# A change to a kernel

A Trainium2 kernel in raw Bass. Each change is traced through the code before it is run; then its result is given, and at the end why.

## The inputs

From the reference program:

~~~python
kernel_name = 'mk_decoder_preln_d1_seqx_r8_5b6403'
~~~

The reference program's inputs, by name, type and shape:

~~~text
x: float32 [32, 128, 128]
ctx_1024: float32 [32, 77, 128]
L0_attn_Wq: float32 [128, 128]
L0_attn_bq: float32 [128]
L0_attn_Wk: float32 [128, 128]
L0_attn_bk: float32 [128]
L0_attn_Wv: float32 [128, 128]
L0_attn_bv: float32 [128]
L0_attn_Wp: float32 [128, 128]
L0_attn_bp: float32 [128]
L0_xattn_Wq: float32 [128, 128]
L0_xattn_bq: float32 [128]
L0_xattn_Wk: float32 [128, 128]
L0_xattn_bk: float32 [128]
L0_xattn_Wv: float32 [128, 128]
L0_xattn_bv: float32 [128]
L0_xattn_Wo: float32 [128, 128]
L0_xattn_bo: float32 [128]
L0_ffn_Wg: float32 [128, 8]
L0_ffn_bg: float32 [8]
L0_ffn_W1: float32 [8, 128, 512]
L0_ffn_b1: float32 [8, 512]
L0_ffn_W2: float32 [8, 512, 128]
L0_ffn_b2: float32 [8, 128]
L0_ffn_gamma: float32 [128]
L0_ffn_beta: float32 [128]
~~~

## The kernel

This version passes the check below. Parts that the changes do not touch are left out, as marked.

~~~python
import concourse.bass as bass
from concourse import mybir
from contextlib import ExitStack
F32 = mybir.dt.float32
F16 = mybir.dt.float16
BF16 = mybir.dt.bfloat16
I32 = mybir.dt.int32
U32 = mybir.dt.uint32
ALU = mybir.AluOpType
ACT = mybir.ActivationFunctionType
AX = mybir.AxisListType
P = 128
SEQS, L, D, LC = 32, 128, 128, 77
H, HD = 16, 8
GS = 4
NG = SEQS // GS
TOK = GS * L
CTOK = GS * LC
NJ, NB = 4, 4
# ... lines 20 to 23 left out
E, HID = 8, 512
NTOK = SEQS * L
TOPK = 2
HC = HID // P
REGION = NTOK + P
ROUND = 8
NT = -(-((NTOK * TOPK) // P + E - 1) // ROUND) * ROUND
PAYW = D + 2
SPARE = E * REGION
YROWS = TOPK * NTOK
# ... lines 34 to 40 left out
EARLY = 5
BETA = 3
NA = ((EARLY + 1) * TOK * TOPK - E * (P - 1)) // P // ROUND * ROUND
class Step:
    def __init__(self, at, slot, cross):
        self.at, self.slot, self.cross = at, slot, cross
        self.seq = slot - LAG if cross else slot
# ... lines 48 to 61 left out
def plan():
# ... lines 63 to 67 left out
    for g in range(NG):
        own = SELF_STEP[g * GS + GS - 1]
        if g >= 2:
            free = SELF_STEP[(g - 2) * GS + GS - 1]
            made = free if g >= 4 else free - 5 + g
            xnt = made - 1 if g >= 4 else made
# ... lines 74 to 102 left out
        last = CROSS_STEP[g * GS + GS - 1]
# ... lines 104 to 141 left out
def decoder_layer(nc, x, ctx_t, w_self, b_self, bp, w_cross, b_cross, bo, wg, bg, w1, b1, w2, b2,
# ... lines 143 to 145 left out
    with stack:
        def sb(name, shape, dt=F32):
            return stack.enter_context(nc.sbuf_tensor(name, shape, dt))
        def pb(name, shape, dt=F32):
            return stack.enter_context(nc.psum_tensor(name, shape, dt))
        def sem(name):
            return stack.enter_context(nc.semaphore(name))
        x_rows = x.rearrange("(g i) l d -> l g i d", i=GS)
        out_rows = out.rearrange("s l d -> l s d")
        routed = nc.dram_tensor("routed", (SPARE + P, PAYW), F32, kind="Internal").ap()
        expert_out = nc.dram_tensor("expert_out", (YROWS + P, D), F32, kind="Internal").ap()
        def parts_in_dram(name, width):
            return nc.dram_tensor(name, (2, P, width), F16, kind="Internal").ap()
# ... lines 159 to 171 left out
        idf = sb("idf", [P, P])
# ... lines 173 to 176 left out
        three_ones = sb("three_ones", [P, P], BF16)
# ... lines 178 to 190 left out
        xnt = sb("xnt", [P, TOK])
# ... lines 192 to 198 left out
        va = sb("va", [P, 2, GS * H * VW + VG])
# ... lines 200 to 208 left out
        x2t = sb("x2t", [P, TOK])
# ... lines 210 to 218 left out
        x2all = sb("x2all", [P, SEQS * D])
        raw = x2all[:, 0:12 * D].rearrange("p (k d) -> p k d", d=D)
        wraw, wraw2, bprow, borow, bvb = raw[:, 0:4, :], raw[:, 4:6, :], raw[:, 6, :], raw[:, 7, :], raw[:, 8:10, :]
        cfull = raw[:, 10:12, :]
        xn3all = sb("xn3all", [P, SEQS * D])
        xn3t = sb("xn3t", [P, TOK])
        pay = sb("pay", [P, 2, GS, TOPK, PAYW])
        lg = sb("lg", [P, GS, E])
        top = sb("top", [P, GS, 8])
        topi = sb("topi", [P, GS, 8], U32)
        topf = sb("topf", [P, GS, TOPK])
        hot = sb("hot", [P, GS, TOPK, E])
        hotb = sb("hotb", [P, GS, E], BF16)
        gap = sb("gap", [P, GS])
        gexp = sb("gexp", [P, GS])
# ... lines 234 to 238 left out
        slot = sb("slot", [P, GS, E])
        picked = sb("picked", [P, GS, TOPK, E])
        destf = sb("destf", [P, GS, TOPK])
        dest = sb("dest", [P, 2, GS, TOPK], I32)
# ... lines 243 to 249 stand in the diff
        countsi = sb("countsi", [1, E], I32)
        tiles = sb("tiles", [1, 3, E])
        taken = sb("taken", [1, 2, E + 1])
        ones8 = sb("ones8", [1, E])
        tab = sb("tab", [1, 4, NT], I32)
        va_all = va[:, :, :].rearrange("p n c -> p (n c)")
# ... lines 256 to 271 stand in the diff
        CHUNKS = SEQS // FC
        CHUNK = TOPK * FC * D
        y2 = [room[:, at * CHUNK:(at + 1) * CHUNK].rearrange("p (k n) -> p k n", k=TOPK)
              for room, at in ((va2_all, 0), (va2_all, 1), (va2_all, 2), (va2_all, 3),
                               (qs_all, 0), (qs_all, 1), (ks_all, 0), (ks_all, 1))]
        halff = sb("halff", [P, SEQS])
        gammar = sb("gammar", [P, D])
        betar = sb("betar", [P, D])
        S = [pb(f"S{i}", [P, 512]) for i in range(2)]
        ST = [pb(f"ST{i}", [P, 512]) for i in range(2)]
        AV = pb("AV", [P, 512])
        SM = pb("SM", [P, 512])
        W = [pb(f"W{i}", [P, 512]) for i in range(2)]
        BANKS = W + ST
        SUM = (S[0], S[1], ST[0], ST[1])
        SUMS, MAXT = AV[:, 0:2 * L], AV[:, 2 * L:2 * L + 64].bitcast(BF16)
        PROJ, TURNED, ROWS = SM[:, 0:D], SM[:, 0:2 * L], SM[:, 0:L]
# ... lines 289 to 291 left out
        s_later = sem("s_later")
# ... lines 293 to 331 left out
        s_gap = sem("s_gap")
        s_gexp = sem("s_gexp")
# ... lines 334 to 353 left out
        def wait_scattered(eng, g, seqs=range(GS)):
            for i in seqs:
                eng.wait_ge(s_scat[g % 2][i], 16 * TOPK * (g // 2 + 1))
        def wait_alone(eng, s, value):
            eng.compute_val(value)
# ... lines 359 to 365 stand in the diff
                    turn((i - 1) // ROUND, (i - 1) % ROUND + 1, lambda k: True)
                between(i)
            eng.wait_ge(s_tab, 2)
            with eng.Fori(NA // ROUND - 1, NT // ROUND - 1) as m:
                for c in range(1, ROUND + 1):
                    turn(m, c, lambda k: True)
            for c in range(1, ROUND + 1):
                turn(NT // ROUND - 1, c, lambda k, c=c: NT - ROUND + c + k < NT)
        ON_POOL = (1, 3)
        LAST = CHUNKS - 1
        def times_gamma(eng, first, seqs, s):
            r3 = xn3all[:, first * D:(first + seqs) * D].rearrange("p (s d) -> p s d", d=D)
            eng.tensor_tensor(r3, r3, gammar[:, :].unsqueeze(1).to_broadcast([P, seqs, D]), ALU.mult).then_inc(s, 1)
# ... lines 379 to 381 left out
        s_fill = sem("s_fill")
        s_tabs = sem("s_tabs")
        s_tab = sem("s_tab")
        s_xr = [sem(f"s_xr{i}") for i in range(ROUND)]
        s_xp = sem("s_xp")
        s_xt = sem("s_xt")
# ... lines 388 to 394 stand in the diff
        s_xb2 = sem("s_xb2")
        s_y2 = [[sem(f"s_y2{k}{i}") for i in range(CHUNKS)] for k in range(TOPK)]
        FIRST_Y2 = 2
        def load_y2(eng, n, k):
            r0 = k * NTOK + n * FC * L
# ... lines 400 to 412 left out
        FIRST = (
            (idf[:, :], ident), (wraw, w_self[:, 0:4, :]), (wself[:, :, :], w_self[:, 4:6, :]), (bself[:, :], b_self), (cosb[:, :], cos_t),
            (sinb[:, :], sin_t),
        ) + tuple((bqk[32 * b:32 * b + 32, :], by_row(b_self, 5, b)) for b in range(NB))
        CONSTS = (
            (idb[:, :], ident_bf), (wraw2, w_cross[:, 0:2, :]), (wcross[:, :, :], w_cross[:, 2:4, :]),
            (bcross[:, :], b_cross), (bprow, bp.partition_broadcast(P)), (borow, bo.partition_broadcast(P)),
        ) + tuple((bqk2[32 * b:32 * b + 32, :], by_row(b_cross, 3, b)) for b in range(NB)) + tuple(
            (onesr[32 * j:32 * j + 32, :, :], ones_rows[32 * j:32 * j + 32, j, :, :]) for j in range(NJ))
# ... lines 422 to 432 stand in the diff
            sp.dma_start(xin[:, 0, :, :], x_rows[:, 0, :, :]).then_inc(s_x[0], 16)
            for dst, src in FIRST:
                sp.dma_start(dst, src).then_inc(s_first, 16)
# ... lines 436 to 440 left out
            def weights(e):
                at = slice(e * HID, (e + 1) * HID)
                sp.dma_start(w1s[:, at], w1[e, :, :]).then_inc(s_wts, 16)
                sp.dma_start(w2s[:, at].rearrange("p (c d) -> p c d", d=D),
# ... lines 445 to 455 left out
            def spread(name, dram, rows, g, first, last):
# ... lines 457 to 460 left out
                for c in range(4):
                    h = c // 2 if first else c % 2
                    sp.dma_start(rows[c::4, :, :], dram[h].rearrange("(b i) n -> i b n", b=NB)).then_inc(s_rep[name], 16)
# ... lines 464 to 497 left out
            for dst, src in LATER:
                sp.dma_start(dst, src).then_inc(s_later, 16)
            for n in range(NS):
# ... lines 501 to 515 left out
                for g in jobs_at(n, "load_ctx"):
                    if g < NG:
# ... lines 518 to 525 left out
            sp.dma_start(routed[SPARE:SPARE + P, :], filler[:, :]).then_inc(s_fill, 16)
            for g in (EARLY - 1, EARLY):
                wait_scattered(sp, g)
            sp.wait_ge(s_tab, 1)
# ... lines 530 to 549 stand in the diff
                wait_scattered(sp, g)
            sp.wait_ge(s_tab, 2)
            with sp.Fori(NA // ROUND, NT // ROUND) as m:
                load_next(m)
            for k in range(4):
                sp.wait_ge(s_sc[k], 16 * NT // 4)
            for n in range(CHUNKS):
                for k in range(TOPK):
                    if not (k and n < FIRST_Y2):
                        load_y2(sp, n, k)
            def store(first, seqs):
                sp.dma_start(out_rows[:, first:first + seqs, :],
                             x2all[:, first * D:(first + seqs) * D].rearrange("p (s d) -> p s d", d=D)).then_inc(s_out, 16)
# ... lines 563 to 571 left out
        def _(pe):
            mm = nc.tensor.matmul
            tr = nc.tensor.transpose
            pe.wait_ge(s_ready, 1)
            pe.wait_ge(s_first, 16 * len(FIRST))
            def heads_of(st, j, b):
                rows = slice(32 * j, 32 * j + 32)
# ... lines 579 to 597 left out
            def shifted(st, m, beside):
# ... lines 599 to 605 left out
                def part(j, b):
                    rows = slice(32 * j, 32 * j + 32)
                    return rows, ST[j % 2][0:st.keys, b * L:(b + 1) * L]
                pair = (2 * m, 2 * m + 1)
                for b in range(NB):
                    for j in pair:
                        rows, o = part(j, b)
# ... lines 613 to 615 left out
                    for j in pair:
                        rows, o = part(j, b)
# ... lines 618 to 643 left out
            def maxima_turned(st):
                pe.wait_ge(s_max, NJ * st.at + NJ)
                tr(MAXT, nmp[:, st.at % 2, :, :].rearrange("p j c -> p (j c)"), idb[:, :]).then_inc(s_maxt, 1)
# ... lines 647 to 653 left out
            def rows_turned(st):
                pe.wait_ge(s_onorm, st.at + 1)
                tr(ROWS, onorm[:, :, :].rearrange("p h c -> p (h c)"), idf[:, :]).then_inc(s_rows, 1)
            def projected(st):
# ... lines 658 to 662 left out
                mm(PROJ, three_ones[0:96, :], c3[0:96, int(st.cross), :], start=False, stop=True).then_inc(s_proj, 1)
            def work(name, g):
# ... lines 665 to 702 left out
                elif name == "log":
                    fb, fc = item("x3t", g)
                    pe.wait_ge(s_wf[fb], fc)
                    if g == 0:
                        pe.wait_ge(s_later, 16 * len(LATER))
                    for i in range(GS):
                        last = mm(w[:, i * E:(i + 1) * E], xn3t[:, i * L:(i + 1) * L], wgs[:, :], start=True, stop=True)
                elif name == "cnt":
                    pe.wait_ge(s_seen, min(g + 2, NG))
# ... lines 712 to 754 left out
            for name, g in FIRST_ITEMS:
                work(name, g)
            pe.wait_ge(s_const, 16 * len(CONSTS))
            pe.wait_ge(s_bvb, 2)
            mm(S[0][:, 0:D], bvb[:, 0, :], wself[:, 1, :], start=True, stop=True).then_inc(s_cbp, 1)
            mm(S[1][:, 0:D], bvb[:, 1, :], wcross[:, 1, :], start=True, stop=True).then_inc(s_cbp, 1)
# ... lines 761 to 775 left out
                pe.wait_ge(s_wf[bank], (len(ITEM_NO) + 1 - bank) // 2)
            pe.wait_ge(s_tab, 1)
            pe.wait_ge(s_wts, 16 * 2 * E)
# ... lines 779 to 830 stand in the diff
            def tokens_of(n):
                if n >= 4:
                    pe.wait_ge(s_norm, (n - 3) * FC)
                mm(SUM[n % 4][:, :], idf[:, :], xn3all[:, n * FC * D:(n + 1) * FC * D], start=True, stop=False)
            for n in range(4):
                tokens_of(n)
            pe.wait_ge(s_yw, NT)
            dense(20, W[0][:, :])
            for n in range(CHUNKS):
                for k in range(TOPK):
                    pe.wait_ge(s_y2[k][n], 16)
                    last = mm(SUM[n % 4][:, :], idf[:, :], y2[n][:, k, :], start=False, stop=(k == TOPK - 1))
# ... lines 843 to 846 left out
        def _(act):
            act.wait_ge(s_ready, 1)
            act.activation(gexp[:, :], half[:, :], ACT.Copy)
# ... lines 850 to 874 left out
            def work(name, g):
                bank, c = item(name, g)
                w = BANKS[bank]
                if name in ("q", "rq", "k", "rk", "log", "pos", "cnt"):
                    return
                act.wait_ge(s_w[bank], c)
                if name == "xnt":
                    move(xnt[:, :], w[:, :], s_wf[bank])
                elif name == "v":
                    move(va[:, g % 2, VG:].rearrange("p (n c) -> p n c", c=VW)[:, :, 0:HD],
                         w[:, :].rearrange("p (n c) -> p n c", c=HD), s_wf[bank])
                elif name == "k2":
                    if g:
                        act.wait_ge(s_park["k2"], 16 * g)
                    act.activation(k2part[:, 0, :], w[:, 0:CTOK], ACT.Identity, bias=bqk2[:, 1:2]).then_inc(s_k2hi, 1)
                elif name == "v2":
                    if g == 0:
                        act.wait_ge(s_set2, 4)
                    move(va2[0:LC, g % 2, VG:].rearrange("p (n c) -> p n c", c=VW)[:, :, 0:HD],
                         w[0:LC, :].rearrange("p (n c) -> p n c", c=HD), s_wf[bank])
                elif name == "x2t":
                    move(x2t[:, :], w[:, :], s_wf[bank])
                elif name == "q2":
                    if g:
                        act.wait_ge(s_park["q2"], 16 * g)
                    act.activation(q2part[:, 0, :], w[:, :], ACT.Identity, bias=bqk2[:, 0:1]).then_inc(s_q2hi, 1)
                elif name == "x3t":
                    move(xn3t[:, :], w[:, :], s_wf[bank])
                    act.activation(pay[:, g % 2, :, 1, 0:D], pay[:, g % 2, :, 0, 0:D], ACT.Copy).then_inc(s_copy, 1)
            def gate(g):
                act.wait_ge(s_gap, g + 1)
                act.activation(gexp[:, :], gap[:, :], ACT.Exp).then_inc(s_gexp, 1)
# ... lines 907 to 926 left out
            def background(st, j):
                for name, g in items_at(st, j):
                    work(name, g)
# ... lines 930 to 933 left out
            for name, g in FIRST_ITEMS:
                if name == "v":
                    act.wait_ge(s_set, SET_STEPS)
                work(name, g)
# ... lines 938 to 948 left out
            act.activation(ve1[:, :], half[:, :], ACT.Gelu)
            act.wait_ge(s_tab, 1)
            def turn(m, c, has):
                if has(1):
# ... lines 953 to 971 stand in the diff
            for n in range(FIRST_Y2):
                load_y2(act, n, 1)
            for i in range(SEQS):
# ... lines 975 to 977 left out
                act.activation(xn3all[:, i * D:(i + 1) * D], r, ACT.Identity,
                               bias=rsf[:, 1, i:i + 1], scale=rsf[:, 0, i:i + 1]).then_inc(s_norm, 1)
        @block.vector
        def _(dve):
            V = nc.vector
            dve.wait_ge(s_ready, 1)
            def bias_rows():
                dve.wait_ge(s_const, 16 * len(CONSTS))
                V.tensor_scalar(bvb[:, 0, :], idf[:, :], 0.0, bself[:, 4:5], ALU.mult, ALU.add).then_inc(s_bvb, 1)
                V.tensor_scalar(bvb[:, 1, :], idf[:, :], 0.0, bcross[:, 2:3], ALU.mult, ALU.add).then_inc(s_bvb, 1)
# ... lines 988 to 994 left out
                V.tensor_tensor(cfull[:, 0, :], S[0][:, 0:D], bprow, ALU.add).then_inc(s_cb, 1)
                V.tensor_tensor(cfull[:, 1, :], S[1][:, 0:D], borow, ALU.add).then_inc(s_cb, 1)
# ... lines 997 to 1012 left out
            def normed_group(g):
                dve.wait_ge(s_nrm1, g * 2 + 2)
                for i in range(GS):
                    V.tensor_scalar(xn1[:, i, :], xin[:, g % XB, i, :], mv1[:, i, 0:1], rs1[:, i:i + 1],
                                    ALU.subtract, ALU.mult).then_inc(s_xn1, 1)
            def maxima(st, p):
# ... lines 1019 to 1021 left out
                V.tensor_reduce(nmp[:, st.at % 2, row_tile(p), 0:NB], S[p % 2][:, 0:NB * st.keys].rearrange("p (b k) -> p b k", b=NB),
                                AX.X, ALU.max, negate=True).then_inc(s_max, 1)
            def norm_rows(st):
# ... lines 1025 to 1030 left out
                V.tensor_tensor(onorm[:, :, :], o[:, :, 0:HD],
                                rden[:, :].unsqueeze(2).to_broadcast([P, H, HD]), ALU.mult).then_inc(s_onorm, 1)
            def row_of(st):
                return x2all[:, st.seq * D:(st.seq + 1) * D] if st.cross else x1[:, st.seq % RING, :]
# ... lines 1035 to 1040 stand in the diff
                    more = xin[:, st.group % XB, st.i, :]
                V.tensor_tensor(row_of(st), PROJ, more, ALU.add).then_inc(s_res, 1)
            def residual_statistics(st):
                n = st.at
# ... lines 1045 to 1050 left out
            def work(name, g):
                bank, c = item(name, g)
                w = BANKS[bank]
                w3 = w[:, :].rearrange("p (i l) -> p i l", i=GS)
                if name in ("q", "rq", "k", "rk"):
                    n = ("q", "rq", "k", "rk").index(name)
                    table, to = (sinb, rb) if n % 2 else (cosb, ra)
                    dve.wait_ge(s_w[bank], c)
                    if n % 2 == 0 and g:
                        dve.wait_ge(s_parts, 2 * (g - 1) + n // 2 + 1)
                    V.scalar_tensor_tensor(
                        to[:, n // 2, :].rearrange("p (i l) -> p i l", i=GS), w3, bqk[:, n:n + 1],
                        table[:, :].unsqueeze(1).to_broadcast([P, GS, L]), ALU.add, ALU.mult).then_inc(s_wf[bank], 1)
                elif name == "k2":
                    dve.wait_ge(s_k2hi, g + 1)
                    V.scalar_tensor_tensor(k2part[:, 1, :], w[:, 0:CTOK], bqk2[:, 1:2], k2part[:, 0, :],
                                           ALU.add, ALU.subtract).then_inc(s_wf[bank], 1)
                elif name == "q2":
                    dve.wait_ge(s_q2hi, g + 1)
                    V.scalar_tensor_tensor(q2part[:, 1, :], w[:, :], bqk2[:, 0:1], q2part[:, 0, :],
                                           ALU.add, ALU.subtract).then_inc(s_wf[bank], 1)
                elif name == "log":
                    choose(g, w, bank, c)
                elif name == "pos":
                    place(g, w, bank, c)
                elif name == "cnt":
                    dve.wait_ge(s_w[bank], c)
                    V.tensor_copy(counts[:, :], w[0:1, 0:E]).then_inc(s_wf[bank], 1)
                    dve.wait_ge(s_wf[bank], c)
# ... lines 1080 to 1086 left out
            def choose(g, w, bank, c):
                dve.wait_ge(s_w[bank], c)
                V.tensor_tensor(lg[:, :, :], w[:, 0:GS * E].rearrange("p (i e) -> p i e", e=E),
                                bgrow[:, :].unsqueeze(1).to_broadcast([P, GS, E]), ALU.add).then_inc(s_wf[bank], 1)
# ... lines 1091 to 1095 left out
            def mark(g):
# ... lines 1097 to 1102 left out
                V.tensor_tensor(hotb[:, :, :], hot[:, :, 0, :], hot[:, :, 1, :], ALU.add).then_inc(s_hot, 1)
                V.tensor_tensor(gap[:, :], top[:, :, 1], top[:, :, 0], ALU.subtract).then_inc(s_gap, 1)
            PLACE = 4
            def place(g, w, bank, c):
# ... lines 1107 to 1115 left out
                dve.wait_ge(s_gexp, g + 1)
                did(V.tensor_scalar(gden[:, :], gexp[:, :], 1.0, None, ALU.add))
                did(V.reciprocal(own[:, :, 0, D], gden[:, :]))
                V.tensor_tensor(own[:, :, 1, D], gexp[:, :], own[:, :, 0, D], ALU.mult).then_inc(s_rowid, 1)
                V.tensor_copy(own[:, :, :, D + 1].bitcast(I32), rowid[:, g * GS:(g + 1) * GS, :]).then_inc(s_rowid, 1)
                dve.wait_ge(s_w[bank], c)
                V.tensor_tensor(slot[:, :, :], w[:, 0:GS * E].rearrange("p (i e) -> p i e", e=E),
                                ebaser.unsqueeze(1).to_broadcast([P, GS, E]), ALU.add).then_inc(s_wf[bank], 1)
# ... lines 1124 to 1140 left out
            def entries(at, n):
                did(V.tensor_scalar(tabf[:, 0, at:at + n], tabf[:, 2, at:at + n], float(HID), None, ALU.mult))
                did(V.tensor_scalar(tabf[:, 3, at:at + n], tabf[:, 2, at:at + n], float(D), None, ALU.mult))
                did(V.tensor_scalar(tabf[:, 2, at:at + n], tabf[:, 2, at:at + n], float(HC), None, ALU.mult))
                V.tensor_copy(tab[:, :, at:at + n], tabf[:, :, at:at + n]).then_inc(s_tab, 1)
            def whole_tiles():
                dve.wait_ge(s_edges, 16)
                did(V.tensor_scalar(counts[:, :], counts[:, :], 0.5 - P, None, ALU.add))
                did(V.memset(ones8[:, :], 1.0))
                did(V.memset(taken[:, :, :], 0.0))
            def count_tiles():
                did(V.tensor_tensor(over[:, :, :], counts[:, :].unsqueeze(2).to_broadcast([1, E, SEQS]),
                                    edges[:, 0:SEQS].unsqueeze(1).to_broadcast([1, E, SEQS]), ALU.is_gt))
                did(V.tensor_reduce(tiles[:, 0, :], over[:, :, :], AX.X, ALU.add))
            def take_tiles():
                did(V.tensor_tensor_scan(tiles[:, 1, :], ones8[:, :], tiles[:, 0, :], 0.0, ALU.mult, ALU.add))
                did(V.tensor_scalar(taken[:, 0, 1:E + 1], tiles[:, 1, :], float(NA), None, ALU.min))
                did(V.tensor_tensor(taken[:, 1, 0:E], taken[:, 0, 1:E + 1], taken[:, 0, 0:E], ALU.subtract))
                did(V.tensor_scalar(tiles[:, 2, :], tiles[:, 0, :], -float(P), float(REGION), ALU.mult, ALU.add))
            def first_owners():
                at_least(tiles[:, 1, :], tiles[:, 2, :], NA)
            def first_sums():
                did(V.tensor_reduce(tabf[:, 2, 0:NA], isof[:, 0, 0:NA, :], AX.X, ALU.add))
                did(V.tensor_reduce(tabf[:, 1, 0:NA], isof[:, 1, 0:NA, :], AX.X, ALU.add))
            def first_entries():
                did(V.tensor_scalar(tabf[:, 0, 0:NA], number[:, 0:NA], float(P), None, ALU.mult))
# ... lines 1167 to 1192 stand in the diff
                entries(NA, NB_)
            def step(st):
                after, before, last = near(st, AHEAD), near(st, -1), near(st, -2)
                if after:
# ... lines 1197 to 1237 left out
            for name, g in FIRST_ITEMS:
                if (name, g) == ("xnt", 1):
                    statistics(1)
                    normed_group(1)
                work(name, g)
# ... lines 1243 to 1253 left out
            experts = {}
            def expert_of(m, c):
                if c not in experts:
                    experts[c] = dve.value_load(tab[0:1, 3, bass.ds(m * ROUND + c, 1)], min_val=0, max_val=(E - 1) * D)
                return experts[c]
            def turn(m, c, has):
                if c == 1:
                    experts.clear()
# ... lines 1262 to 1310 stand in the diff
                for i in range(FC):
                    V.bn_stats(stf[:, n * FC + i, :], SUM[n % 4][:, i * D:(i + 1) * D]).then_inc(s_rawf, 1)
                dve.wait_ge(s_rawf, (n + 1) * FC)
                for i in range(n * FC, (n + 1) * FC):
                    V.bn_aggr(mvf[:, i, :], stf[:, i, :]).then_inc(s_stf, 1)
                dve.wait_ge(s_stf, (n + 1) * FC)
                V.tensor_scalar(nmf[:, n * FC:(n + 1) * FC], mvf[:, n * FC:(n + 1) * FC, 0], -1.0, None, ALU.mult).then_inc(s_nmean, 1)
            gammas = 0
            def part_out(n, first, seqs):
# ... lines 1320 to 1328 left out
                if n < BETA:
                    dve.wait_ge(s_xb, n + 1)
                else:
                    dve.wait_ge(s_xb2, n - BETA + 1)
                V.tensor_tensor(x2all[:, at], xn3all[:, at], x2all[:, at], ALU.add).then_inc(s_fin, 1)
# ... lines 1334 to 1345 left out
        def _(pool):
            G = nc.gpsimd
            G.memset(half[:, :], -0.5).then_inc(s_ready, 1)
            pool.wait_ge(s_ready, 1)
            def set_up():
                G.memset(va[:, :, :], 0.0).then_inc(s_set, 1)
                G.memset(minus1[:, :], -1.0).then_inc(s_set, 1)
                G.memset(halff[:, :], -0.5).then_inc(s_set, 1)
                G.memset(nmp[:, :, :, :], 0.0).then_inc(s_set, 1)
                G.memset(three_ones[:, :], 0.0).then_inc(s_set, 1)
                pool.wait_ge(s_set, 5)
                for k in range(3):
                    G.memset(three_ones[32 * k:32 * k + 1, :], 1.0).then_inc(s_set, 1)
                    pool.wait_ge(s_set, 6 + k)
                G.memset(va[:, :, VG:].rearrange("p r (n c) -> p r n c", c=VW)[:, :, :, HD], 1.0).then_inc(s_set, 1)
# ... lines 1361 to 1366 stand in the diff
                pool.wait_ge(s_none, 4)
                G.tensor_copy(seenb[:, :], seen[:, :]).then_inc(s_seen, 1)
            def set_up_values(k):
                G.memset(va2[:, k, :], 0.0).then_inc(s_set2, 1)
                pool.wait_ge(s_set2, 2 * k + 1)
                G.memset(va2[:, k, VG:].rearrange("p (n c) -> p n c", c=VW)[:, :, HD], 1.0).then_inc(s_set2, 1)
            def norm_group(g):
                pool.wait_ge(s_st1, g * GS + GS)
                G.tensor_scalar(ve1[:, :], mv1[:, :, 1], EPS, None, ALU.add).then_inc(s_nrm1, 1)
                pool.wait_ge(s_nrm1, g * 2 + 1)
                G.tensor_tensor(rs1[:, :], ve1[:, :], half[:, :], ALU.pow).then_inc(s_nrm1, 1)
            def turned(g, k):
                for name in (("q", "rq"), ("k", "rk"))[k]:
                    bank, c = item(name, g)
                    pool.wait_ge(s_wf[bank], c)
                G.tensor_tensor(ra[:, k, :], ra[:, k, :], rb[:, k, :], ALU.add).then_inc(s_sum, 1)
# ... lines 1383 to 1388 stand in the diff
                pool.wait_ge(s_x1, n + 1)
                G.tensor_scalar(ve2[:, :], var, EPS, None, ALU.add).then_inc(s_nrm2, 1)
                pool.wait_ge(s_nrm2, 2 * n + 1)
                G.tensor_tensor(rs2[:, :], ve2[:, :], half[:, 0:1], ALU.pow).then_inc(s_nrm2, 1)
                pool.wait_ge(s_nrm2, 2 * n + 2)
                if not st.cross:
                    G.tensor_scalar(xn2[:, st.seq % (2 * GS), :], x1[:, st.seq % RING, :], mean, rs2[:, :],
                                    ALU.subtract, ALU.mult).then_inc(s_xn2, 1)
                else:
# ... lines 1398 to 1404 left out
                    G.tensor_scalar(pay[:, st.group % 2, st.i, 0, 0:D], x2all[:, st.seq * D:(st.seq + 1) * D], mean, rs2[:, :],
                                    ALU.subtract, ALU.mult).then_inc(s_xn2, 1)
            def count(g):
                bank, c = item("pos", g)
                pool.wait_ge(s_wf[bank], c)
                G.tensor_tensor(gsum[:, :, :], hotb[:, 0:2, :], hotb[:, 2:4, :], ALU.add).then_inc(s_counted, 1)
                for k in range(2):
                    pool.wait_ge(s_counted, 3 * g + k + 1)
                    G.tensor_tensor(seen[:, :], seen[:, :], gsum[:, k, :], ALU.add).then_inc(s_counted, 1)
                pool.wait_ge(s_counted, 3 * g + 3)
                G.tensor_copy(seenb[:, :], seen[:, :]).then_inc(s_seen, 1)
            def scatter(g, i, k):
                pool.wait_ge(s_pay, g + 1)
                pool.wait_ge(s_rowid, 2 * g + 2)
                pool.wait_ge(s_copy, g + 1)
                pool.indirect_dma_start(
                    out=routed, out_offset=bass.IndirectOffsetOnAxis(ap=dest[:, g % 2, i, k:k + 1].bitcast(U32), axis=0),
                    in_=pay[:, g % 2, i, k, :], in_offset=None, bounds_check=SPARE - 1, oob_is_err=False).then_inc(s_scat[g % 2][i], 16)
            def scatters(n, place):
                for g, i, k in jobs_at(n, ("scatter", place)):
                    scatter(g, i, k)
            def add_beta(g):
                if g == 0:
                    pool.wait_ge(s_later, 16 * len(LATER))
                at = slice(g * GS * D, (g + 1) * GS * D)
                r = x2all[:, at].rearrange("p (s d) -> p s d", d=D)
                G.tensor_tensor(r, r, betar[:, :].unsqueeze(1).to_broadcast([P, GS, D]), ALU.add).then_inc(s_xb, 1)
            def step(st):
# ... lines 1433 to 1438 left out
                for g, k in jobs_at(n, "low"):
                    low_part(g, k)
                scatters(n, 1)
                if n in (1, 2):
# ... lines 1443 to 1448 stand in the diff
                    count(g)
                for g in jobs_at(n, "beta"):
                    add_beta(g)
                if n >= LATE:
# ... lines 1453 to 1462 left out
                turned(1, k)
                low_part(1, k)
            norm_group(2)
# ... lines 1466 to 1490 stand in the diff
                pool.wait_ge(s_nmean, n + 1)
                G.tensor_scalar(rsf[:, 1, at], mvf[:, at, 1], EPS, None, ALU.add).then_inc(s_rsf, 1)
                pool.wait_ge(s_rsf, 2 * n + 1)
                G.tensor_tensor(rsf[:, 0, at], rsf[:, 1, at], halff[:, at], ALU.pow).then_inc(s_rsf, 1)
                pool.wait_ge(s_rsf, 2 * n + 2)
                G.tensor_tensor(rsf[:, 1, at], nmf[:, at], rsf[:, 0, at], ALU.mult).then_inc(s_rsfm, 1)
            for n in range(CHUNKS + 1):
                if n < CHUNKS:
                    inverse_deviations(n)
                if n - 1 in ON_POOL:
                    pool.wait_ge(s_norm, n * FC)
                    times_gamma(G, (n - 1) * FC, FC, s_gam[1])
ARRAYS = ("x", "ctx_t", "w_self", "b_self", "bp", "w_cross", "b_cross", "bo", "wg", "bg", "w1", "b1", "w2", "b2",
          "gamma", "beta", "cos_t", "sin_t", "sel_q", "sel_k", "ones_rows", "ident", "ident_bf", "upper", "ebase",
          "row_id", "tile_edge", "fill")
def layout(inputs):
# ... lines 1507 to 1510 left out
    a = {"x": g["x"], "ctx_t": np.ascontiguousarray(g["ctx_1024"].transpose(2, 0, 1).reshape(D, SEQS * LC))}
# ... lines 1512 to 1540 left out
    rows = np.zeros((P, NJ, NB, P), bf16)
# ... lines 1542 to 1566 left out
~~~

## The check

Each version is built for the chip and then run in the instruction-level simulator with its race detector on. The run must end, and the outputs must be finite and agree with the reference within bounds. A version can fail by a data race, a semaphore race, a deadlock, NaN or inf, wrong values, a read of memory that it has not written, or a refusal by the build. The simulator fills memory that was never written with NaN and refuses most reads of bytes that still belong to an earlier tile. The race detector takes semaphore waits and drains, with what follows from them, as order. Queue order serves between TensorE's matmuls and transposes, except in the row-tile case below; on another engine it does not order a compute instruction's write after an earlier compute instruction's read, whatever the distance. It also counts as data races, when nothing orders them, two engines on one PSUM bank and 32-partition quadrant, reads included; two matmuls from different row tiles of one tiling mode into one bank and quadrant; and two Pool instructions in which different Q7 cores both read or both write the same 16 partitions, the cores being counted from each operand's start partition. A wait on an engine's compute instruction covers its earlier compute instructions. Most reads of SBUF or PSUM bytes last written under another tensor's name are refused, padding included.

## Change 1, to the kernel above

~~~diff
--- before.py
+++ after.py
@@ -243,7 +243,10 @@
         w1s = sb("w1s", [P, E * HID])
         w2s = sb("w2s", [P, E * HID])
         b1s = sb("b1s", [P, E * HC])
-        b2row = sb("b2row", [P, E * D])
+        b2c = sb("b2c", [P, E * D], BF16)
+        b2row, b2gone = x2all[:, 24 * D:24 * D + E * D], x2all[:, 16 * D:16 * D + E * D]
+        below = sb("below", [P, 1])
+        euler = sb("euler", [P, GS])
         edges = sb("edges", [1, SEQS + NT])
         filler = sb("filler", [P, PAYW])
         counts = sb("counts", [1, E])
@@ -256,16 +259,14 @@
         va2_all = va2[:, :, :].rearrange("p n c -> p (n c)")
         xr = ks_all[:, 0:ROUND * PAYW].rearrange("p (r c) -> p r c", c=PAYW)
         w1c = va_all[:, 0:2 * HID].rearrange("p (k n) -> p k n", k=2)
-        ht = va_all[:, 2 * HID:4 * HID].rearrange("p (k q n) -> p k q n", k=2, q=HC)
-        xt = va_all[:, 4 * HID:4 * HID + 2 * P].rearrange("p (k n) -> p k n", k=2)
-        ys = va_all[:, 4 * HID + 2 * P:4 * HID + 4 * P].rearrange("p (k n) -> p k n", k=2)
-        yw = va_all[:, 4 * HID + 4 * P:4 * HID + 8 * P].rearrange("p (k n) -> p k n", k=4)
-        rest = va_all[:, 4 * HID + 8 * P:]
-        stf = rest[:, 0:6 * SEQS].rearrange("p (s c) -> p s c", c=6)
-        mvf = rest[:, 6 * SEQS:8 * SEQS].rearrange("p (s c) -> p s c", c=2)
-        rsf = rest[:, 8 * SEQS:10 * SEQS].rearrange("p (k s) -> p k s", k=2)
-        nmf = rest[:, 10 * SEQS:11 * SEQS]
-        tabf = rest[0:1, 11 * SEQS:11 * SEQS + 4 * NT].rearrange("p (k n) -> p k n", k=4)
+        ht = va_all[:, 2 * HID:6 * HID].rearrange("p (k q n) -> p k q n", k=4, q=HC)
+        xt = va_all[:, 6 * HID:6 * HID + 4 * P].rearrange("p (k n) -> p k n", k=4)
+        yw = va_all[:, 6 * HID + 4 * P:6 * HID + 8 * P].rearrange("p (k n) -> p k n", k=4)
+        stf = xnt[:, 0:6 * SEQS].rearrange("p (s c) -> p s c", c=6)
+        mvf = xnt[:, 6 * SEQS:8 * SEQS].rearrange("p (s c) -> p s c", c=2)
+        rsf = xnt[:, 8 * SEQS:10 * SEQS].rearrange("p (k s) -> p k s", k=2)
+        nmf = xnt[:, 10 * SEQS:11 * SEQS]
+        tabf = x2t[0:1, 0:4 * NT].rearrange("p (k n) -> p k n", k=4)
         isof = qs_all[0:1, 0:2 * NT * E].rearrange("p (k n e) -> p k n e", k=2, e=E)
         over = qs_all[0:1, 2 * NT * E:2 * NT * E + E * SEQS].rearrange("p (e n) -> p e n", e=E)
         FC = 4
@@ -359,7 +360,7 @@
             eng.wait_ge(s_ready, 1)
             eng.wait_ge(s, value)
         def expert_turns(eng, turn, between):
-            for i in range(-2, NA - ROUND + 1):
+            for i in range(-3, NA - ROUND + 1):
                 if i <= ROUND:
                     turn(0, i, lambda k, i=i: i + k >= 0)
                 else:
@@ -388,7 +389,8 @@
         s_h = sem("s_h")
         s_gelu = sem("s_gelu")
         s_y = sem("s_y")
-        s_ys = sem("s_ys")
+        s_b2c = sem("s_b2c")
+        s_w1c = sem("s_w1c")
         s_yw = sem("s_yw")
         s_sc = [sem(f"s_sc{i}") for i in range(4)]
         s_xb = sem("s_xb")
@@ -422,11 +424,12 @@
         LATER = (
             (upperb[:, :], upper), (etab[:, :, :], ebase), (wgs[:, :], wg), (rowid[:, :, :], row_id),
             (bgrow[:, :], bg.partition_broadcast(P)), (b1s[:, :], b1),
-            (b2row[:, :], b2.rearrange("e d -> (e d)").partition_broadcast(P)),
+            (b2row, b2.rearrange("e d -> (e d)").partition_broadcast(P)),
             (gammar[:, :], gamma.partition_broadcast(P)), (betar[:, :], beta.partition_broadcast(P)),
         )
         SET_STEPS = 9
         C3 = 9
+        B2C = 8
         block = stack.enter_context(nc.Block())
         @block.sync
         def _(sp):
@@ -530,20 +533,22 @@
             def load(m, c):
                 row = sp.value_load(tab[0:1, 1, bass.ds(m * ROUND + c, 1)], min_val=0, max_val=SPARE)
                 sp.dma_start(xr[:, c, :], routed[bass.ds(row, P), :]).then_inc(s_xr[c], 16)
-            def load_next(m):
+            def load_next(m, behind=None):
                 for c in range(ROUND):
                     sp.wait_ge(s_sc[c % 4], m * 32 - 16 + 16 * (c // 4))
                     load(m, c)
+                    if behind:
+                        behind(c)
+            def end_region(e):
+                n = sp.value_load(countsi[0:1, e:e + 1], min_val=0, max_val=NTOK)
+                sp.dma_start(routed[bass.ds(n + e * REGION, P), :], filler[:, :]).then_inc(s_fill, 16)
             for c in range(ROUND):
                 load(0, c)
             keep(NG - 1)
             load_next(1)
             load_next(2)
             sp.wait_ge(s_cnti, 1)
-            for e in range(E):
-                c = sp.value_load(countsi[0:1, e:e + 1], min_val=0, max_val=NTOK)
-                sp.dma_start(routed[bass.ds(c + e * REGION, P), :], filler[:, :]).then_inc(s_fill, 16)
-            load_next(3)
+            load_next(3, end_region)
             load_next(4)
             sp.wait_ge(s_fill, 16 * (E + 1))
             for g in (NG - 2, NG - 1):
@@ -779,52 +784,62 @@
             experts = {}
             def expert_of(m, c):
                 if c not in experts:
-                    experts[c] = pe.value_load(tab[0:1, 0, bass.ds(m * ROUND + c, 1)], min_val=0, max_val=(E - 1) * HID)
+                    experts[c] = (
+                        pe.value_load(tab[0:1, 0, bass.ds(m * ROUND + c, 1)], min_val=0, max_val=(E - 1) * HID),
+                        pe.value_load(tab[0:1, 3, bass.ds(m * ROUND + c, 1)], min_val=0, max_val=(E - 1) * D))
                 return experts[c]
             def turn(m, c, has):
                 if c == 1:
                     experts.clear()
-                e = expert_of(m, c) if has(0) else None
-                if has(2):
-                    n, k, r = m * ROUND + c + 2, (c + 2) % 2, (c + 2) % ROUND
-                    pe.wait_ge(s_xr[r], (m + (c + 2) // ROUND) * 16 + 16)
-                    tr(W[k][:, 0:P], xr[:, r, 0:D], idf[:, :]).then_inc(s_xp, 1)
                 if has(1):
                     n, k = m * ROUND + c + 1, (c + 1) % 2
                     pe.wait_ge(s_xt, n + 1)
+                    pe.wait_ge(s_w1c, n + 1)
+                    if has(-1):
+                        pe.wait_ge(s_gelu, n - 1)
                     for q in range(HC):
-                        last = mm(S[k][:, q * P:(q + 1) * P], w1c[:, k, q * P:(q + 1) * P], xt[:, k, :],
+                        last = mm(S[k][:, q * P:(q + 1) * P], w1c[:, k, q * P:(q + 1) * P], xt[:, (c + 1) % 4, :],
                                   start=True, stop=True)
                     last.then_inc(s_h, 1)
-                    if c + 1 <= ROUND:
-                        expert_of(m, c + 1)
-                if has(0):
-                    n, k = m * ROUND + c, c % 2
-                    if not has(1) and has(-2):
-                        pe.wait_ge(s_ys, n - 1)
+                if has(3):
+                    n, k, r = m * ROUND + c + 3, (c + 3) % 2, (c + 3) % ROUND
+                    pe.wait_ge(s_xr[r], (m + (c + 3) // ROUND) * 16 + 16)
+                    if has(1):
+                        pe.wait_ge(s_xt, n - 1)
+                    tr(W[k][:, 0:P], xr[:, r, 0:D], idf[:, :]).then_inc(s_xp, 1)
+                if has(-1):
+                    n, k = m * ROUND + c - 1, (c - 1) % 2
+                    e, e2 = expert_of(m, c - 1)
+                    if c < ROUND:
+                        expert_of(m, c)
                     pe.wait_ge(s_gelu, n + 1)
                     if isinstance(m, int) and n == 0:
                         pe.wait_ge(s_ot, NS)
                     if isinstance(m, int) and n == 1:
                         pe.wait_ge(s_res, NS)
+                    if has(-3):
+                        pe.wait_ge(s_yw, n - 1)
+                    o = (AV, SM)[k][:, 0:D]
+                    mm(o, three_ones[0:96, :], b2c[0:96, bass.ds(e2, D)], start=True, stop=False)
                     for q in range(HC):
-                        last = mm((AV, SM)[k][:, 0:D], ht[:, k, q, :], w2s[:, bass.ds(e + q * D, D)],
-                                  start=(q == 0), stop=(q == HC - 1))
+                        last = mm(o, ht[:, (c - 1) % 4, q, :], w2s[:, bass.ds(e + q * D, D)],
+                                  start=False, stop=(q == HC - 1))
                     last.then_inc(s_y, 1)
             def between(i):
-                if i == -2:
+                if i == -3:
                     sums_turned(STEPS[-1])
                 if i == -1:
                     rows_turned(STEPS[-1])
                 if i == 0:
                     projected(STEPS[-1])
+                if i == 4:
+                    work("x3t", NG - 1)
                 if i == 5:
-                    work("x3t", NG - 1)
-                if i == 7:
                     work("log", NG - 1)
-                if i == 10:
+                if i == 9:
                     work("pos", NG - 1)
                     work("cnt", NG - 1)
+            pe.wait_ge(s_b2c, B2C)
             expert_turns(pe, turn, between)
             for k in range(2):
                 pe.wait_ge(s_keep[k], 16 * NG // 2)
@@ -953,19 +968,17 @@
                     n, k = m * ROUND + c + 1, (c + 1) % 2
                     b = act.value_load(tab[0:1, 2, bass.ds(n, 1)], min_val=0, max_val=(E - 1) * HC)
                     act.wait_ge(s_h, n + 1)
-                    if has(-1):
-                        act.wait_ge(s_y, n - 1)
+                    if has(-3):
+                        act.wait_ge(s_y, n - 3)
                     for q in range(HC):
-                        last = act.activation(ht[:, k, q, :], S[k][:, q * P:(q + 1) * P], ACT.Gelu,
+                        last = act.activation(ht[:, (c + 1) % 4, q, :], S[k][:, q * P:(q + 1) * P], ACT.Gelu,
                                               bias=b1s[:, bass.ds(b + q, 1)])
                     last.then_inc(s_gelu, 1)
             def between(i):
-                if i == -1:
+                if i == -2:
                     rows_out(STEPS[-1])
-                if i == 5:
+                if i == 4:
                     work("x3t", NG - 1)
-                if i == 8:
-                    gate(NG - 1)
             expert_turns(act, turn, between)
             for k in range(4):
                 act.wait_ge(s_sc[k], 16 * NT // 4)
@@ -1035,6 +1048,8 @@
             def residual(st):
                 dve.wait_ge(s_proj, st.at + 1)
                 if st.cross:
+                    if st.seq == 16:
+                        dve.wait_ge(s_b2c, B2C)
                     dve.wait_ge(s_res, SELF_STEP[st.seq] + 1)
                     more = x1[:, st.seq % RING, :]
                 else:
@@ -1167,26 +1182,30 @@
                 did(V.tensor_tensor(tabf[:, 1, 0:NA], tabf[:, 0, 0:NA], tabf[:, 1, 0:NA], ALU.add))
                 entries(0, NA)
             NB_ = NT - NA
-            def other_tiles():
+            def other_counts():
                 V.tensor_copy(countsi[:, :], counts[:, :]).then_inc(s_cnti, 1)
                 did(V.tensor_tensor(over[:, :, :], counts[:, :].unsqueeze(2).to_broadcast([1, E, SEQS]),
                                     edges[:, 0:SEQS].unsqueeze(1).to_broadcast([1, E, SEQS]), ALU.is_gt))
                 did(V.tensor_reduce(tiles[:, 0, :], over[:, :, :], AX.X, ALU.add))
+            def other_tiles():
                 did(V.tensor_scalar(taken[:, 0, :], taken[:, 1, :], float(P), None, ALU.mult))
                 did(V.tensor_scalar(tiles[:, 2, :], tiles[:, 0, :], -float(P), float(REGION), ALU.mult, ALU.add))
                 did(V.tensor_tensor(tiles[:, 2, :], tiles[:, 2, :], taken[:, 0, 1:E + 1], ALU.add))
                 did(V.tensor_tensor(tiles[:, 0, :], tiles[:, 0, :], taken[:, 1, 0:E], ALU.subtract))
                 did(V.tensor_tensor_scan(tiles[:, 1, :], ones8[:, :], tiles[:, 0, :], 0.0, ALU.mult, ALU.add))
-            def other_experts():
+            def other_owners():
                 at_least(tiles[:, 1, :], tiles[:, 2, :], NB_)
+            def other_sums():
                 did(V.tensor_reduce(tabf[:, 2, NA:], isof[:, 0, 0:NB_, :], AX.X, ALU.add))
                 did(V.tensor_reduce(tabf[:, 1, NA:], isof[:, 1, 0:NB_, :], AX.X, ALU.add))
-            def other_entries():
+            def other_rows():
                 rows, mine = tabf[:, 0, NA:], tabf[:, 1, NA:]
                 did(V.tensor_scalar(tabf[:, 3, NA:], tabf[:, 2, NA:], float(E - 1), None, ALU.is_le))
                 did(V.tensor_scalar(rows, number[:, 0:NB_], float(P), taken[:, 0, 0:1], ALU.mult, ALU.add))
                 did(V.tensor_tensor(rows, rows, mine, ALU.add))
                 did(V.tensor_scalar(rows, rows, -float(SPARE), None, ALU.add))
+            def other_entries():
+                rows, mine = tabf[:, 0, NA:], tabf[:, 1, NA:]
                 did(V.tensor_tensor(rows, rows, tabf[:, 3, NA:], ALU.mult))
                 did(V.tensor_scalar(mine, rows, float(SPARE), None, ALU.add))
                 did(V.tensor_scalar(tabf[:, 2, NA:], tabf[:, 2, NA:], float(E - 1), None, ALU.min))
@@ -1262,49 +1281,54 @@
                 if has(2):
                     n, k = m * ROUND + c + 2, (c + 2) % 2
                     e = expert_of(m, c + 2)
-                    if has(0) and not has(-1):
+                    if has(0):
                         dve.wait_ge(s_h, n - 1)
-                    V.tensor_copy(w1c[:, k, :], w1s[:, bass.ds(e * (HID // D), HID)])
+                    V.tensor_copy(w1c[:, k, :], w1s[:, bass.ds(e * (HID // D), HID)]).then_inc(s_w1c, 1)
+                if has(3):
+                    n, k = m * ROUND + c + 3, (c + 3) % 2
                     dve.wait_ge(s_xp, n + 1)
-                    V.tensor_copy(xt[:, k, :], W[k][:, 0:P]).then_inc(s_xt, 1)
-                    if has(3) and c + 1 <= ROUND:
+                    V.tensor_copy(xt[:, (c + 3) % 4, :], W[k][:, 0:P]).then_inc(s_xt, 1)
+                    if c + 1 <= ROUND:
                         expert_of(m, c + 3)
-                if has(0):
-                    n, k, r = m * ROUND + c, c % 2, c % ROUND
-                    e = expert_of(m, c)
+                if has(-1):
+                    n, k, r = m * ROUND + c - 1, (c - 1) % 2, (c - 1) % ROUND
                     dve.wait_ge(s_y, n + 1)
-                    V.tensor_tensor(ys[:, k, :], (AV, SM)[k][:, 0:D], b2row[:, bass.ds(e, D)], ALU.add).then_inc(s_ys, 1)
-                    dve.wait_ge(s_ys, n + 1)
-                    if has(-4):
-                        dve.wait_ge(s_sc[c % 4], (m * 2 + c // 4) * 16)
-                    V.tensor_scalar(yw[:, c % 4, :], ys[:, k, :], xr[:, r, D:D + 1], None, ALU.mult).then_inc(s_yw, 1)
+                    if has(-5):
+                        dve.wait_ge(s_sc[(c - 1) % 4], (m * 2 + (c - 1) // 4) * 16)
+                    V.tensor_scalar(yw[:, (c - 1) % 4, :], (AV, SM)[k][:, 0:D], xr[:, r, D:D + 1], None, ALU.mult).then_inc(s_yw, 1)
             def add_beta(g):
                 at = slice(g * GS * D, (g + 1) * GS * D)
                 r = x2all[:, at].rearrange("p (s d) -> p s d", d=D)
                 V.tensor_tensor(r, r, betar[:, :].unsqueeze(1).to_broadcast([P, GS, D]), ALU.add).then_inc(s_xb2, 1)
             def between(i):
-                if i == -2:
+                if i == -3:
                     norm_rows(STEPS[-1])
                 if i == 0:
                     residual(STEPS[-1])
                     residual_statistics(STEPS[-1])
-                if i == 7:
+                if i == 5:
                     work("log", NG - 1)
+                if i == 6:
                     mark(NG - 1)
+                if i == 9:
+                    work("pos", NG - 1)
                 if i == 10:
-                    work("pos", NG - 1)
                     work("cnt", NG - 1)
-                if i == 11:
+                    other_counts()
+                if i == 12:
                     other_tiles()
-                if i == 13:
-                    other_experts()
-                if i == 15:
+                if i == 14:
+                    other_owners()
+                if i == 16:
+                    other_sums()
+                if i == 18:
+                    other_rows()
+                if i == 20:
                     other_entries()
-                if i == 20:
                     dve.wait_ge(s_later, 16 * len(LATER))
                     dve.wait_ge(s_xn2, NS)
-                if 20 <= i < 30 and i % 2 == 0:
-                    add_beta(BETA + (i - 20) // 2)
+                if 22 <= i < 32 and i % 2 == 0:
+                    add_beta(BETA + (i - 22) // 2)
             expert_turns(dve, turn, between)
             def chunk_statistics(n):
                 dve.wait_ge(s_add, n + 1)
@@ -1361,6 +1385,7 @@
             def set_up_later():
                 pool.dma_start(filler[:, :], fill).then_inc(s_filler, 16)
                 G.memset(onesb[:, :], 1.0).then_inc(s_none, 1)
+                G.memset(euler[:, :], 2.718281828459045)
                 G.memset(seen[:, :], 0.0).then_inc(s_none, 1)
                 G.memset(seenb[:, :], 0.0).then_inc(s_none, 1)
                 G.memset(pay[:, :, :, :, :], 0.0).then_inc(s_none, 1)
@@ -1383,6 +1408,18 @@
             def low_part(g, k):
                 pool.wait_ge(s_rhi, 2 * g + k + 1)
                 G.tensor_tensor(rpart[:, k, 1, :], ra[:, k, :], rpart[:, k, 0, :], ALU.subtract).then_inc(s_parts, 1)
+            def bias_part(n):
+                if n == 0:
+                    pool.wait_ge(s_later, 16 * len(LATER))
+                    G.tensor_tensor(below[:, :], idf[:, 32:33], idf[:, 64:65], ALU.add).then_inc(s_b2c, 1)
+                else:
+                    pool.wait_ge(s_b2c, n)
+                if n in (1, 4, 7):
+                    G.tensor_copy(b2c[:, :], b2row).then_inc(s_b2c, 1)
+                if n in (2, 5):
+                    G.tensor_scalar(b2gone, b2c[:, :], below[:, :] if n == 2 else idf[:, 64:65], None, ALU.mult).then_inc(s_b2c, 1)
+                if n in (3, 6):
+                    G.tensor_tensor(b2row, b2row, b2gone, ALU.subtract).then_inc(s_b2c, 1)
             def norm_instance(st):
                 n = st.at
                 mean, var = mv2[:, n % 2, 0:1], mv2[:, n % 2, 1:2]
@@ -1443,6 +1480,8 @@
                     set_up_values(n - 1)
                 if n == 3:
                     set_up_later()
+                if 6 <= n < 6 + B2C:
+                    bias_part(n - 6)
                 for g, k in jobs_at(n, "sum"):
                     turned(g, k)
                 for g in jobs_at(n, "count"):
@@ -1466,25 +1505,32 @@
             for st in STEPS:
                 step(st)
             norm_instance(STEPS[-2])
-            for i in range(2):
-                for k in range(TOPK):
-                    scatter(NG - 2, i, k)
+            scatter(NG - 2, 0, 0)
+            scatter(NG - 2, 0, 1)
             norm_instance(STEPS[-1])
             def turn(m, c, has):
-                if has(0):
+                if has(-1):
+                    at = c - 1
                     if isinstance(m, int):
-                        pool.wait_ge(s_yw, m * ROUND + c + 1)
+                        pool.wait_ge(s_yw, m * ROUND + c)
                     else:
-                        wait_alone(pool, s_yw, m * ROUND + c + 1)
+                        wait_alone(pool, s_yw, m * ROUND + c)
                     pool.indirect_dma_start(
                         out=expert_out,
-                        out_offset=bass.IndirectOffsetOnAxis(ap=xr[:, c % ROUND, D + 1:D + 2].bitcast(U32), axis=0),
-                        in_=yw[:, c % 4, :], in_offset=None, bounds_check=YROWS - 1, oob_is_err=False).then_inc(s_sc[c % 4], 16)
+                        out_offset=bass.IndirectOffsetOnAxis(ap=xr[:, at % ROUND, D + 1:D + 2].bitcast(U32), axis=0),
+                        in_=yw[:, at % 4, :], in_offset=None, bounds_check=YROWS - 1, oob_is_err=False).then_inc(s_sc[at % 4], 16)
+            def last_gate():
+                pool.wait_ge(s_gap, NG)
+                G.tensor_tensor(gexp[:, :], euler[:, :], gap[:, :], ALU.pow).then_inc(s_gexp, 1)
             def between(i):
-                if i in (0, 1, 2, 3):
-                    scatter(NG - 2, 2 + i // 2, i % 2)
-                if 12 <= i < 20:
-                    scatter(NG - 1, (i - 12) // 2, i % 2)
+                if 1 <= i < 12 and i % 2:
+                    n = 2 + i // 2
+                    scatter(NG - 2, n // 2, n % 2)
+                if i == 6:
+                    last_gate()
+                if 13 <= i < 29 and i % 2:
+                    n = (i - 13) // 2
+                    scatter(NG - 1, n // 2, n % 2)
             expert_turns(pool, turn, between)
             def inverse_deviations(n):
                 at = slice(n * FC, (n + 1) * FC)
~~~

### Trace

1. The hunks, in order.
   - `b2row` becomes x2all columns 24D to 32D and `b2gone` columns 16D to 24D; `b2c` (BF16), `below` and `euler` are new.
   - `va_all` is recut: `ht` and `xt` get four slots and `ys` goes. `stf`, `mvf`, `rsf`, `nmf` move to `xnt`, `tabf` to `x2t`.
   - Turns start at -3. `s_ys` goes; `s_b2c` and `s_w1c` come; `B2C = 8`.
   - SP: region-end fills are interleaved with `load_next(3)`.
   - PE: order is H(i+1), transpose(i+3), Y(i-1) with the bias as a matmul. ACT: four `ht` slots, no last gate.
   - DVE: seq 16 waits on `s_b2c`; table work is split; w1c, xt and yw are retimed.
   - Pool: `euler`, `bias_part`, `last_gate`, shifted scatters.

2. Sizes. NT = 72 and NA = 40. `va_all` is now used to 6*512+8*128 = 4096 columns. VW is left out, but `va2_all` yields four y2 chunks of 1024, which suggests VW = 32, so 2*(64*32+VG) is at least 4096. `xnt` uses 352 of 512 and `tabf` uses 288 of 512. SBUF shrinks: 4096 bytes go, 2048+4+16 come.

3. Bias split. n=0 makes `below` one at partitions 32 and 64 (count 1). n=1 writes b2c = bf16(b2) (2). n=2 and n=3 subtract it at 32 and 64 (4). n=4 recopies (5). n=5 and n=6 subtract at 64 only (7). n=7 recopies (8). Rows 0, 32, 64 hold high, middle and low, and `three_ones` is one exactly there; the rest is finite times zero. Each step waits for the previous count. `idf` at n=0: Pool has waited on `s_wf` in `turned`, DVE on `s_w`, PE on `s_first`, so the load is ordered.

4. Does x2all overwrite b2row too soon? `raw` ends at 12D. The residual of seq 16 has `dve.wait_ge(s_b2c, B2C)`, and later seqs follow on DVE. Pool finishes at step 13 and its `s_later` wait concerns DMAs issued before SP's loop. `add_beta` on Pool covers groups below 3. Closed, for overwrite and for deadlock.

5. Does `tabf` overwrite live x2t? x2t(7) is read by PE for q2(7). DVE evacuates q2(7) through `s_q2hi`, which follows PE's matmul, so a table write after that is ordered. The table follows x3t, log, pos and cnt of group 5 plus several stages. Its exact step is left out, so this stays a residual risk. `stf` is written only after `s_add`, later than every PE read of xnt.

6. PE first trips. i=-3: transpose(0) to W[0]. i=-2: transpose(1). i=-1: H(0) needs `s_xt` 1 and `s_w1c` 1, from DVE i=-3 and i=-2; transpose(2) needs `s_xt` 1, so W[0] is free. i=0: H(1), transpose(3) with `s_xt` 2. i=1: H(2) waits `s_gelu` 1, freeing S[0]; Y(0) waits `s_gelu` 1 and `s_ot`. i=2: Y(1) in SM waits `s_res` NS. i=3: Y(2) waits `s_yw` 1, so AV has been read. Middle trip i=20: H(21) waits `s_gelu` 20, gelu(19); transpose(23) waits `s_xt` 22, xt(21); Y(19) waits `s_yw` 18, yw(17). All are exact. Last, m=8, c=8: only has(-1) and below hold, so Y(71) runs and none is lost.

7. DVE. w1c(i+2) waits `s_h` i+1, so H(i) has left that slot. xt(i+3) reuses the slot of tile i-1, covered by that wait. First xt writes follow `s_xp`, hence PE's last reads of va. yw(n) with n=i-1 waits `s_sc` 16*(n//4): n=4 gives (0+4//4)*16 = 16, scatter of tile 0. ACT gelu(n) waits `s_y` n-3, that is Y(n-4), for its four slots.

8. Expert caches. PE key c-1 is loaded afresh at c=1 as key 0 (tile 8m); c=8 uses key 7 and preloads nothing. DVE keys c+2 are renewed at c=1 as key 3. Static turns reach tile 35, below NA = 40, before the second `s_tab` wait.

9. Deadlock test. PE i waits DVE i-1 for w1c, and that needs PE i-1 at most. SP loads tile 8 after `keep(NG-1)`, whose waits are left out; even if they need x3t(7), PE and ACT do it at between(4), before transpose(8) at turn 5. The ACT between(-2) `rows_out` needs PE between(-1), whose turn needs no ACT. log at 5, mark at 6, `last_gate` at 6, pos at 9, cnt at 9 and 10 are in dependency order. SP's `s_cnti` comes at DVE 10, and tile 24 is needed at PE 21.

10. Is `euler` unordered, having no increment? Later Pool memsets raise `s_none`, and `pool.wait_ge(s_none, 4)` covers earlier Pool compute instructions. Closed.

11. gexp changes writer. Pool waits `s_gap` NG, which covers DVE's earlier reads in place(6); DVE had waited `s_gexp` 7 there, so ACT's writes and increments come first and Pool's is the eighth. pow with two SBUF tensors is a form Pool already runs, and the value is e^gap, the old Exp.

12. Pool scatters. Before the turns: (0,0), (0,1). Odd i 1 to 11 give n = 2 to 7; odd i 13 to 27 give group 7, n = 0 to 7, after `s_pay` from DVE 9. All 16 are issued. Expert scatter(i-1) waits `s_yw` i, correct.

13. SP fills. `load_next(3, end_region)` calls it for c = 0 to 7, and E = 8; with the spare fill, `s_fill` reaches 16*9. Early tiles are full tiles of rows counted through group 5, while fills begin at the final counts, so rows are disjoint. Reuse of xr still waits for the scatter of the tile eight back, which implies yw and the transpose.

14. Bias matmul legality. BF16 K=96 opens the group and fp32 K=128 follows; `projected` mixes a BF16 three_ones matmul into its fp32 group too. The Trainium skill says the first matmul clears the bank's bits over the written quadrants and later ones accumulate, which fits start=True on the bias and False after. Only one group is open in AV or SM. After the turns, tokens into S[0] and S[1] follow Y(71)'s `s_gelu` 72.

15. Weighing. No printed line shows a fault. The riskiest access is `tabf` in x2t, ordered if it follows DVE's q2(7) evacuation; its placement is unseen. Next is the x2all scratch, closed by the seq 16 wait on `s_b2c`. The forecast is a pass.

Verdict before the run: it passes the check (chance of passing: 82 in 100).

### Result

The version passed the check.

## Why change 1 passed

A near version failed with a data race:

~~~text
RaceCondition: Single-core race (core 0)
WRITE(va) without proper synchronization with prior op READ(va) which is PE instruction #5222, but this WRITE is only synchronized with PE instructions through #5220.
Prior Instruction I-7769 :  PE Matmult wait:S[s_xt]>=1 out=[dt.float32@S0_set:[[512, 128], [1, 128]]] in=[dt.float32@va_set+3072:[[4128, 128], [1, 128]], dt.float32@va_set:[[4128, 128], [1, 128]]] start_tensor_calc=True stop_tensor_calc=True tile_size=(128, 128) tile_position=(0, 0) 
Current Instruction I-16049 : DVE TensorCopy out=[dt.float32@va_set:[[4128, 128], [1, 512]]] in=[dt.float32@w1s_set:R[DVE_tmp_16054][[4096, 128], [1, 512]]] 
~~~

From that version to this one:

~~~diff
--- before.py
+++ after.py
@@ -391,4 +391,5 @@
         s_y = sem("s_y")
         s_b2c = sem("s_b2c")
+        s_w1c = sem("s_w1c")
         s_yw = sem("s_yw")
         s_sc = [sem(f"s_sc{i}") for i in range(4)]
@@ -794,4 +795,5 @@
                     n, k = m * ROUND + c + 1, (c + 1) % 2
                     pe.wait_ge(s_xt, n + 1)
+                    pe.wait_ge(s_w1c, n + 1)
                     if has(-1):
                         pe.wait_ge(s_gelu, n - 1)
@@ -1282,5 +1284,5 @@
                     if has(0):
                         dve.wait_ge(s_h, n - 1)
-                    V.tensor_copy(w1c[:, k, :], w1s[:, bass.ds(e * (HID // D), HID)])
+                    V.tensor_copy(w1c[:, k, :], w1s[:, bass.ds(e * (HID // D), HID)]).then_inc(s_w1c, 1)
                 if has(3):
                     n, k = m * ROUND + c + 3, (c + 3) % 2
~~~

The tightest point is the weight copy `w1c`, now one DVE turn later than its `xt`. Turn i copies w1c(i+2), then xt(i+3), so xt(n) is made in turn n-3 and w1c(n) in turn n-2. `pe.wait_ge(s_xt, n + 1)` therefore no longer covers w1c(n). The line that does is `pe.wait_ge(s_w1c, n + 1)`, fed by `.then_inc(s_w1c, 1)` on the copy.

The near version lacks both. Its message names the matmul with `wait:S[s_xt]>=1` into S0, reading va at 0 (`w1c` slot 0) and at 3072 (6*512, `xt` slot 0): this is H(0). The DVE TensorCopy writes 512 columns at va 0. Tile 2's copy into that slot waits `s_h` 1, which covers H(0), so the unordered write is tile 0's own copy. H(0) could read the slot before its weights arrived.

The rule, from the code and the message: a semaphore raised by an earlier DVE instruction says nothing about a later one. Slot reuse is kept by `dve.wait_ge(s_h, n - 1)`, which makes w1c(n) wait for H(n-2).

On a chip. No chip run of this version is shown, and a pass in the simulator leaves that open.

The trace in hindsight. The forecast was right. Step 6 decided it: it gave H(0) both waits, "from DVE i=-3 and i=-2", and steps 7 and 9 closed slot reuse and the cycle. Step 5 left the placement of the table write into `x2t` open because those lines are left out; the pass settles that for the simulator only. Step 2 inferred VW = 32; the message's row of 4128 columns agrees with it and holds the 4096 used. Step 13's claim that early tiles and fills touch disjoint rows leans partly on unprinted table code. The last step ranked `tabf` as riskiest, while the near version broke at `w1c`.

To carry over. When a software-pipelining change moves one of two operand copies to a later turn than the other, check that the consumer waits on a count raised by the later copy as well, starting with the first tile.
